# A change to a kernel

A Trainium2 kernel in raw Bass. Each change is traced through the code before it is run; then its result is given, and at the end why.

## The inputs

From the reference program:

~~~python
kernel_name = 'mk_vit_tower_d2_tok_img256_r4_8f6474'
~~~

The reference program's inputs, by name, type and shape:

~~~text
x: float32 [128, 1, 64, 1000]
L0_tok_weight: float32 [1600, 64]
L0_tok_bias: float32 [64]
L0_attn_Wq: float32 [64, 64]
L0_attn_Wk: float32 [64, 64]
L0_attn_Wv: float32 [64, 64]
L0_attn_Wo: float32 [64, 64]
L0_ffn_router_w1: float32 [64, 32]
L0_ffn_router_b1: float32 [32]
L0_ffn_router_w2: float32 [32, 6]
L0_ffn_router_b2: float32 [6]
L0_ffn_expert_w1: float32 [6, 64, 64]
L0_ffn_expert_b1: float32 [6, 64]
L0_ffn_expert_w2: float32 [6, 64, 64]
L0_ffn_expert_b2: float32 [6, 64]
L0_ffn_expert_w3: float32 [6, 64, 64]
L0_ffn_expert_b3: float32 [6, 64]
L1_attn_Wq_comp: float32 [64, 64]
L1_attn_Wkv_comp: float32 [64, 64]
L1_attn_Wqc: float32 [64, 48]
L1_attn_Wqr: float32 [64, 16]
L1_attn_Wkc: float32 [64, 48]
L1_attn_Wkr: float32 [64, 16]
L1_attn_Wv: float32 [64, 64]
L1_ffn_router_w: float32 [8, 64]
L1_ffn_w1: float32 [8, 64, 64]
L1_ffn_b1: float32 [8, 64]
L1_ffn_w2: float32 [8, 64, 64]
L1_ffn_b2: float32 [8, 64]
~~~

## The kernel

This version passes the check below. Parts that the changes do not touch are left out, as marked.

~~~python
from contextlib import ExitStack
import concourse.bass as bass
import numpy as np
from concourse import mybir
F32 = mybir.dt.float32
F32R = mybir.dt.float32r
BF16 = mybir.dt.bfloat16
ALU = mybir.AluOpType
ACT = mybir.ActivationFunctionType
AX_X = mybir.AxisListType.X
B = 128
R = 64
T = 1000
PW, SW = 25, 12
L = (T - PW) // SW + 1
D = 64
G = 8
NG = B // G
NPAIR = G // 2
HALF = NPAIR * L
E0, E1 = 6, 8
EP = 8
RH = 32
ROPE0 = 48
EPS = 1e-5
BIG = 1e30
NR = 9 * EP
# ... lines 28 to 33 stand in the diff
def constants():
    l = np.arange(L)
    count = np.maximum(l, 1).astype(np.float32)
    relu_mask = (l[:, None] <= l[None, :]).astype(np.float32) / count[None, :]
    causal_bias = np.where(l[None, :] <= l[:, None], 0.0, -BIG).astype(np.float32)
    half = (D - ROPE0) // 2
    theta = (np.float32(1.0) / np.power(np.float32(10000.0), np.arange(half, dtype=np.float32) / np.float32(half))).astype(np.float32)
    angle = (np.arange(L, dtype=np.float32)[:, None] * theta[None, :]).astype(np.float32)
    cos, sin = np.cos(angle).astype(np.float32), np.sin(angle).astype(np.float32)
    rope_c, rope_s = np.ones((2, D, L), np.float32), np.zeros((2, D, L), np.float32)
    for i in range(half):
        rope_c[:, ROPE0 + 2 * i] = rope_c[:, ROPE0 + 2 * i + 1] = cos[:, i]
        rope_s[:, ROPE0 + 2 * i] = -sin[:, i]
        rope_s[:, ROPE0 + 2 * i + 1] = sin[:, i]
    out = {
        "c_ident": np.eye(128, dtype=np.float32),
        "c_relu_mask": relu_mask,
        "c_causal_bias": causal_bias,
        "c_rope_c": rope_c.reshape(2 * D, L),
        "c_rope_s": rope_s.reshape(2 * D, L),
    }
    for tag, E in (("0", E0), ("1", E1)):
        sel = np.zeros((3, 3, EP, E // 2, 2, D), np.float32)
        part = np.zeros((3, 3, EP, 3), np.float32)
        for e in range(E):
            sel[:, 0, e, e // 2, e % 2, :] = 1.0
        for j in range(3):
            part[:, j, :, j] = 1.0
        out["c_sel" + tag] = sel.reshape(9 * EP, E // 2 * 2 * D)
        out["c_part" + tag] = part.reshape(9 * EP, 3)
        out["c_first" + tag] = np.tile((E - np.arange(E)).astype(np.float32), (L, 1))
    return out
def in_groups(step, first=0):
    for g in range(first, NG):
        step(g)
def exists(g):
    return 0 <= g < NG
def wait(eng, sem, value):
    if value > 0:
        eng.wait_ge(sem, value)
class Chain:
    def __init__(self, eng, sem):
        self.eng, self.sem, self.k = eng, sem, 0
    def mark(self, ins):
        ins.then_inc(self.sem, 1)
        self.k += 1
    def settle(self):
        if self.k:
            self.eng.wait_ge(self.sem, self.k)
    def __call__(self, ins):
        self.mark(ins)
        self.settle()
class Tiles:
    pass
def slots(t, g):
    return t[:, g * G:g * G + G, :]
def slot(t, g, b):
    return t[:, g * G + b, :]
def column(t, g, b):
    return t[:, g * G + b:g * G + b + 1]
def build(nc, A, out):
    with ExitStack() as ctx:
        def sb(name, shape, dt=F32):
            return ctx.enter_context(nc.sbuf_tensor(name, shape, dt))
        banks = [ctx.enter_context(nc.psum_tensor(f"bank{i}", [128, 512], F32)) for i in range(8)]
        h = sb("h", [L, B, D])
        stats = sb("stats", [L, B, 6])
        mean = sb("mean", [L, B])
        rstd = sb("rstd", [L, B])
        tmp = sb("tmp", [L, 3, B])
        centred = sb("centred", [L, G, D])
        ident = sb("ident", [128, 128])
        ident16 = sb("ident16", [128, 128], BF16)
        def sem(name):
            return ctx.enter_context(nc.semaphore(name))
        attn = [relu_weights(nc, A, sb, sem, ident), rope_weights(nc, A, sb, sem, ident)]
        moe = [moe_weights(nc, A, sb, sem, layer) for layer in (0, 1)]
        shared = (h, stats, mean, rstd, tmp, centred)
        xn_once = [sb(f"xn_once{p}", [L, G * D]) for p in range(3)]
        norm = [LayerNorm(sem, "ln0", shared, xn_once, False, False)]
        stage_patches(nc, A, banks, h, stats, ident, ident16, attn, moe, norm[0])
        xn_twice = [sb(f"xn_twice{p}", [L, G * 2 * D]) for p in range(3)]
        norm += [LayerNorm(sem, f"ln{i}", shared, xn_twice if i % 2 else xn_once, i % 2 == 1, i == 1) for i in (1, 2, 3)]
        Z = zeroed_tiles(sb, sem)
        stage_relu_attention(nc, banks, h, stats, ident, attn[0], norm[0], norm[1], Z)
        stage_moe(nc, banks, h, stats, ident, ident16, 0, moe[0], norm[1], norm[2], Z, None)
        stage_rope_attention(nc, banks, h, stats, ident, attn[1], norm[2], norm[3], Z)
        stage_moe(nc, banks, h, stats, ident, ident16, 1, moe[1], norm[3], None, Z, out)
def zeroed_tiles(sb, sem):
    Z = Tiles()
    Z.z = [sb(f"z{p}", [128, NPAIR, 2, L]) for p in (0, 1)]
    Z.v = [sb(f"v{p}", [128, NPAIR * 2 * D]) for p in range(4)]
    Z.pt = [sb(f"pt{p}", [128, G, L]) for p in (0, 1)]
    Z.cp = sb("cp", [L, 2 * G, 3, 3, EP], BF16)
    Z.ct = [sb(f"ct{p}", [128, G, L], BF16) for p in (0, 1)]
    Z.rh = sb("rh", [128, G, L])
    Z.pool_cleared, Z.dve_cleared = sem("z_pool_cleared"), sem("z_dve_cleared")
    return Z
def stage_patches(nc, A, banks, h, stats, ident, ident16, attn, moe, following):
    with ExitStack() as ctx:
        def sb(name, shape, dt=F32):
            return ctx.enter_context(nc.sbuf_tensor(name, shape, dt))
        def sem(name):
# ... lines 137 to 149 stand in the diff
        stored = sem("patches_stored")
        own = sem("patches_own")
        sum_bank = [banks[0:2], banks[2:4]]
# ... lines 153 to 158 stand in the diff
                def load(g):
                    for q in (0, 1):
                        sp.dma_start(image[g % 3][:, 2 * q:2 * q + 2, :], x[:, NPAIR * g + 2 * q:NPAIR * g + 2 * q + 2, :]).then_inc(loaded[g % 3][q], 16)
                for g in range(3):
# ... lines 163 to 186 stand in the diff
                    for s in (0, 1):
                        act.activation(fm[u % 2][s][:], sum_bank[u % 2][s][:, 0:HALF], ACT.Gelu, bias=bias[:]).then_inc(activated, 1)
                    for W in LOAD_IN.get(u, ()):
                        (*attn, *moe)[W].load(act)
                    for g in (2 * u, 2 * u + 1):
# ... lines 192 to 198 stand in the diff
                    if u >= 1:
                        pe.wait_ge(stored, u)
                    for s in (0, 1):
                        pe.wait_ge(activated, 2 * u + 1 + s)
# ... lines 203 to 229 stand in the diff
                    if u in MULTIPLY_IN:
                        k = MULTIPLY_IN.index(u)
                        for i in (0, 1):
                            attn[i].multiply(pe, k, banks[6 + i])
# ... lines 234 to 247 stand in the diff
                        ins = dve.tensor_copy(h[:, UNIT * u + s:UNIT * u + UNIT:2, :], turn_bank[s][0:L, :].rearrange("p (b d) -> p b d", d=D))
                    ins.then_inc(stored, 1)
                def statistics(g):
# ... lines 251 to 264 stand in the diff
                        statistics(2 * u - 1)
                    if u in MULTIPLY_IN:
                        k = MULTIPLY_IN.index(u)
                        for i in (0, 1):
                            attn[i].place(dve, k, banks[6 + i])
                    if u in PREPARE_IN:
                        moe[PREPARE_IN.index(u)].prepare(dve)
                    for g in (2 * u, 2 * u + 1):
                        LayerNorm.after_dve(dve, g, None, following)
                store(NU - 1)
                statistics(NG - 2)
class LayerNorm:
    def __init__(self, sem, name, shared, xn, doubled, delay):
        self.h, self.stats, self.mean, self.rstd, self.tmp, self.centred = shared
        self.doubled = doubled
        self.xn = xn
        self.delay = delay
        self.own, self.varied = sem(name + "_own"), sem(name + "_varied")
        self.rooted, self.scaled = sem(name + "_rooted"), sem(name + "_scaled")
        self.shifted, self.normed = sem(name + "_shifted"), sem(name + "_normed")
        self.k = 0
    def link(self, dve, ins):
        self.k += 1
        ins.then_inc(self.own, 1)
        dve.wait_ge(self.own, self.k)
    def vary(self, dve, half):
        cols = slice(half * B // 2, (half + 1) * B // 2)
        even, odd = self.stats[:, cols, 1], self.stats[:, cols, 4]
        var, d, q = (self.tmp[:, i, cols] for i in range(3))
        n = D // 2
        self.link(dve, dve.tensor_tensor(d, even, odd, ALU.subtract))
        self.link(dve, dve.scalar_tensor_tensor(var, d, float(n * n) / D / D, d, ALU.mult, ALU.mult))
        self.link(dve, dve.tensor_tensor(q, self.stats[:, cols, 2], self.stats[:, cols, 5], ALU.add))
        self.link(dve, dve.scalar_tensor_tensor(var, q, 1.0 / D, var, ALU.mult, ALU.add))
        dve.tensor_scalar(var, var, EPS, None, ALU.add).then_inc(self.varied, 1)
        self.link(dve, dve.tensor_tensor(d, even, odd, ALU.add))
        self.link(dve, dve.tensor_scalar(self.mean[:, cols], d, 0.5, None, ALU.mult))
    def root(self, act, half):
        cols = slice(half * B // 2, (half + 1) * B // 2)
        act.wait_ge(self.varied, half + 1)
        act.activation(self.rstd[:, cols], self.tmp[:, 0, cols], ACT.Sqrt).then_inc(self.rooted, 1)
    def invert(self, dve, half):
        cols = slice(half * B // 2, (half + 1) * B // 2)
        var, d, q = (self.tmp[:, i, cols] for i in range(3))
        rstd = self.rstd[:, cols]
        dve.wait_ge(self.varied, half + 1)
        dve.wait_ge(self.rooted, half + 1)
        self.link(dve, dve.reciprocal(d, rstd))
        self.link(dve, dve.tensor_tensor(q, d, d, ALU.mult))
        self.link(dve, dve.tensor_tensor(q, q, var, ALU.mult))
        self.link(dve, dve.tensor_scalar(q, q, -0.5, 1.5, ALU.mult, ALU.add))
        dve.tensor_tensor(rstd, d, q, ALU.mult).then_inc(self.scaled, 1)
    def rows(self, g):
        t = self.xn[g % 3][:]
        return t.rearrange("p (b a d) -> p b a d", a=2, d=D) if self.doubled else t.rearrange("p (b d) -> p b d", d=D)
    def normalise(self, pool, g):
        pool.wait_ge(self.scaled, 2 if g >= NG // 2 else 1)
        wait(pool, self.normed, g)
        mean, rstd = (t[:, G * g:G * g + G].unsqueeze(2) for t in (self.mean, self.rstd))
        pool.tensor_tensor(self.centred[:], slots(self.h, g), mean.broadcast_to([L, G, D]), ALU.subtract).then_inc(self.shifted, 1)
        pool.wait_ge(self.shifted, g + 1)
        if self.doubled:
            pool.tensor_tensor(self.rows(g), self.centred[:].unsqueeze(2).broadcast_to([L, G, 2, D]),
                               rstd.unsqueeze(3).broadcast_to([L, G, 2, D]), ALU.mult).then_inc(self.normed, 1)
        else:
            pool.tensor_tensor(self.rows(g), self.centred[:], rstd.broadcast_to([L, G, D]), ALU.mult).then_inc(self.normed, 1)
    @staticmethod
    def after_dve(dve, g, mine, following):
        if mine is not None and g == 0:
            for b in range(G):
                ins = dve.bn_stats(slot(mine.stats, NG - 1, b), slot(mine.h, NG - 1, b))
            mine.link(dve, ins)
        if mine is not None and g == 1:
            mine.vary(dve, 1)
        if mine is not None and g == 2 + mine.delay:
            mine.invert(dve, 1)
        if following is not None and g == 10:
            if mine is not None:
                dve.wait_ge(mine.normed, NG // 2)
            following.vary(dve, 0)
# ... lines 345 to 352 left out
def relu_weights(nc, A, sb, sem, ident):
# ... lines 354 to 359 left out
    loaded, cleared, in_bank, placed = sem("ra_loaded"), sem("ra_cleared"), sem("ra_in_bank"), sem("ra_placed")
    def clear(pool):
        for t in (W.qk, W.vo):
            pool.memset(t[:], 0.0).then_inc(cleared, 1)
    def load(eng):
        for i, n in enumerate(("L0_attn_Wq", "L0_attn_Wk", "L0_attn_Wv", "L0_attn_Wo")):
            eng.dma_start(raw[:, i, :], A[n]).then_inc(loaded, 16)
        eng.dma_start(W.mask[:], A["c_relu_mask"]).then_inc(loaded, 16)
    def multiply(pe, k, bank):
        if k == 0:
            pe.wait_ge(loaded, 5 * 16)
# ... lines 371 to 378 left out
    def place(dve, k, bank):
        dve.wait_ge(cleared, 2)
# ... lines 381 to 388 left out
def rope_weights(nc, A, sb, sem, ident):
# ... lines 390 to 396 left out
    loaded, cleared, in_bank, placed = sem("sa_loaded"), sem("sa_cleared"), sem("sa_in_bank"), sem("sa_placed")
    def clear(pool):
        pool.memset(W.w[:], 0.0).then_inc(cleared, 1)
    def load(eng):
        for i, n in enumerate(("L1_attn_Wq_comp", "L1_attn_Wkv_comp")):
            eng.dma_start(comp[:, i, :], A[n]).then_inc(loaded, 16)
        for i, n in enumerate(("L1_attn_Wqc", "L1_attn_Wkc")):
            eng.dma_start(heads[:, i, 0:ROPE0], A[n]).then_inc(loaded, 16)
        for i, n in enumerate(("L1_attn_Wqr", "L1_attn_Wkr")):
            eng.dma_start(heads[:, i, ROPE0:D], A[n]).then_inc(loaded, 16)
        eng.dma_start(heads[:, 2, :], A["L1_attn_Wv"]).then_inc(loaded, 16)
        eng.dma_start(W.rope[:, 0, :], A["c_rope_c"]).then_inc(loaded, 16)
        eng.dma_start(W.rope[:, 1, :], A["c_rope_s"]).then_inc(loaded, 16)
        eng.dma_start(W.bias[:], A["c_causal_bias"]).then_inc(loaded, 16)
    def multiply(pe, k, bank):
        if k == 0:
            pe.wait_ge(loaded, 10 * 16)
# ... lines 414 to 422 left out
    def place(dve, k, bank):
# ... lines 424 to 427 left out
        dve.wait_ge(cleared, 1)
        for s in (0, 1):
            rows, cols = slice(s * D, (s + 1) * D), slice(s * D, (s + 1) * D)
            for i, at in ((0, 0), (1, 1), (2, 4)):
                dve.tensor_copy(W.w[rows, at, cols], bank[rows, D * i:D * i + D])
# ... lines 433 to 437 left out
def stage_relu_attention(nc, banks, h, stats, ident, W, mine, following, Z):
    with ExitStack() as ctx:
        def sb(name, shape, dt=F32):
            return ctx.enter_context(nc.sbuf_tensor(name, shape, dt))
        def sem(name):
            return ctx.enter_context(nc.semaphore("ra_" + name))
# ... lines 444 to 457 left out
        with nc.Block() as block:
# ... lines 459 to 477 left out
            def _(act):
                def copy_x(g):
                    act.wait_ge(x_turned, g + 1)
                    act.activation(xt[g % 2][:], x_bank[:, 0:HALF], ACT.Copy).then_inc(x_ready, 1)
                def copy_qv(g):
# ... lines 483 to 486 left out
                    for s in (0, 1):
                        rows = slice(s * D, (s + 1) * D)
                        act.activation(qz[g % 2][rows, :, s, :], q_bank[rows, 0:HALF].rearrange("p (j l) -> p j l", l=L), ACT.Copy).then_inc(q_ready, 1)
# ... lines 490 to 493 left out
                    act.activation(v[g % 3][0:L, :], v_bank[0:L, :], ACT.Copy).then_inc(v_ready, 1)
# ... lines 495 to 505 left out
            def _(pe):
                def turn(g):
                    pe.wait_ge(normed, g + 1)
                    wait(pe, x_ready, g)
                    for j in range(NPAIR):
                        mm = pe.transpose(x_bank[:, L * j:L * j + L], mine.rows(g)[:, 2 * j:2 * j + 2, :], ident[0:L, 0:L])
                    mm.then_inc(x_turned, 1)
                def project(g):
# ... lines 514 to 517 left out
                    for j in range(NPAIR):
# ... lines 519 to 547 left out
            def _(dve):
# ... lines 549 to 558 left out
                def step(g):
                    for c in (0, 1):
                        dve.wait_ge(scored, 2 * g + 1 + c)
                        wait(dve, mixed, g - 1)
                        dve.scalar_tensor_tensor(
                            pt[g % 2][0:L, NPAIR * c:NPAIR * c + NPAIR, :], s_bank[c][0:L, 0:HALF].rearrange("p (b l) -> p b l", l=L), 0.0,
                            W.mask[:].unsqueeze(1).broadcast_to([L, NPAIR, L]), ALU.max, ALU.mult).then_inc(weighed, 1)
# ... lines 566 to 573 left out
def stage_rope_attention(nc, banks, h, stats, ident, W, mine, following, Z):
    with ExitStack() as ctx:
        def sb(name, shape, dt=F32):
            return ctx.enter_context(nc.sbuf_tensor(name, shape, dt))
        def sem(name):
            return ctx.enter_context(nc.semaphore("sa_" + name))
        w, rope, bias = W.w, W.rope, W.bias
        xt = [sb(f"sa_xt{p}", [128, HALF]) for p in (0, 1)]
        turn_c = sb("sa_turn_c", [128, 2, NPAIR, L])
        turn_s = sb("sa_turn_s", [128, 2, NPAIR, L])
        q = [sb(f"sa_q{p}", [128, NPAIR, L]) for p in (0, 1)]
# ... lines 585 to 618 left out
        with nc.Block() as block:
            @block.gpsimd
            def _(pool):
# ... lines 622 to 625 left out
                def rotate(g):
# ... lines 627 to 633 left out
                    for s in (0, 1):
                        ins = pool.tensor_tensor(kz[p][s * D:(s + 1) * D, :, s, :], turn_c[s * D:(s + 1) * D, 1],
                                                 turn_s[s * D:(s + 1) * D, 1], ALU.add)
                        ins.then_inc(rotated, 1)
# ... lines 638 to 648 left out
            def _(act):
                def copy_x(g):
                    act.wait_ge(x_turned, g + 1)
                    act.activation(xt[g % 2][:], xo_bank[:, 0:HALF], ACT.Copy).then_inc(x_ready, 1)
                def copy_v(g):
                    act.wait_ge(v_done, g + 1)
                    wait(act, mixed, g - 3)
                    act.activation(v[g % 4][0:L, :], v_bank[0:L, :], ACT.Copy).then_inc(v_ready, 1)
                def copy_p(g):
                    act.wait_ge(p_turned, g + 1)
                    wait(act, mixed, g - 1)
                    for c in (0, 1):
                        act.activation(pt[g % 2][0:L, NPAIR * c:NPAIR * c + NPAIR, :], p_bank[c][0:L, 0:HALF].rearrange("p (b l) -> p b l", l=L),
                                       ACT.Copy).then_inc(p_ready, 1)
# ... lines 663 to 687 left out
            def _(pe):
                def turn(g):
# ... lines 690 to 692 left out
                    for j in range(NPAIR):
# ... lines 694 to 707 left out
                def project_v(g):
                    wait(pe, v_ready, g)
                    for j in range(NPAIR):
# ... lines 711 to 720 left out
                def turn_p(g):
                    pe.wait_ge(sin_done, min(g + 3, NG))
                    pe.wait_ge(raised, G * g + G)
                    for b in range(G):
                        mm = pe.transpose(p_bank[b // NPAIR][0:L, L * (b % NPAIR):L * (b % NPAIR) + L], prob[g % 2][:, b, :], ident[0:L, 0:L])
# ... lines 726 to 760 left out
            def _(dve):
                def rope_parts(g):
                    dve.wait_ge(qk_done, g + 1)
                    wait(dve, rotated, 3 * g)
                    for i in (0, 1):
                        ins = dve.tensor_tensor(turn_c[:, i], qk_bank[i][:, 0:HALF].rearrange("p (j l) -> p j l", l=L),
                                                rope[:, 0, :].unsqueeze(1).broadcast_to([128, NPAIR, L]), ALU.mult)
                    ins.then_inc(cos_done, 1)
                    dve.wait_ge(sw_done, g + 1)
                    for i in (0, 1):
                        ins = dve.tensor_tensor(turn_s[:, i], sw_bank[i][:, 0:HALF].rearrange("p (j l) -> p j l", l=L),
                                                rope[:, 1, :].unsqueeze(1).broadcast_to([128, NPAIR, L]), ALU.mult)
                    ins.then_inc(sin_done, 1)
                def mask(g):
                    for c in (0, 1):
                        dve.wait_ge(scored, 2 * g + 1 + c)
                        dve.tensor_tensor(masked[g % 2][:, NPAIR * c:NPAIR * c + NPAIR, :], s_bank[c][0:L, 0:HALF].rearrange("p (b l) -> p b l", l=L),
                                          bias[:].unsqueeze(1).broadcast_to([L, NPAIR, L]), ALU.add).then_inc(biased, 1)
# ... lines 779 to 812 left out
def moe_weights(nc, A, sb, sem, layer):
    last = layer == 1
    E = E1 if last else E0
# ... lines 816 to 832 left out
    W.part = sb(tag + "part", [NR, 3])
# ... lines 834 to 841 left out
    W.loaded, W.cleared, W.prepared = sem(tag + "loaded"), sem(tag + "cleared"), sem(tag + "prepared")
    zeroed = (W.wr_raw, W.bo, W.bo_raw, W.sel) + (() if last else (W.w2, W.wr2))
    W.n_loads, W.n_prepared = 0, 14
    def clear(pool):
        for i, t in enumerate(zeroed):
            pool.memset(t[:], 0.0).then_inc(W.cleared, 1)
            pool.wait_ge(W.cleared, i + 1)
    def load(eng):
        def get(dst, src):
            W.n_loads += 1
            eng.dma_start(dst, src).then_inc(W.loaded, 16)
        w_in, b_in = A["L1_ffn_w1" if last else "L0_ffn_expert_w1"], A["L1_ffn_b1" if last else "L0_ffn_expert_b1"]
        w_out, b_out = A["L1_ffn_w2" if last else "L0_ffn_expert_w3"], A["L1_ffn_b2" if last else "L0_ffn_expert_b3"]
        eng.wait_ge(W.cleared, len(zeroed))
        with nc.allow_non_contiguous_dma(reason="small biases"):
# ... lines 857 to 862 left out
            get(W.part[:], A[f"c_part{layer}"])
# ... lines 864 to 878 left out
    def prepare(dve):
        done = 0
        def link(ins):
            nonlocal done
            done += 1
            ins.then_inc(W.prepared, 1)
            dve.wait_ge(W.prepared, done)
        dve.wait_ge(W.loaded, W.n_loads * 16)
        for raw, hi, lo in ((W.w1_raw, W.w1_hi, W.w1_lo),) + (() if last else ((W.wr_raw, W.wr_hi, W.wr_lo),)):
            link(dve.tensor_copy(hi[:], raw[:]))
            link(dve.tensor_tensor(lo[:], raw[:], hi[:].bitcast(F32), ALU.subtract))
# ... lines 890 to 893 left out
        for j in range(3):
            src = W.bo_raw if j == 0 else W.bo_rest
            link(dve.tensor_copy(W.bo_part[:], src[:]))
            if j == 0:
                link(dve.tensor_scalar(W.bo_sum[:], W.bo_part[:], W.part[:, j:j + 1], None, ALU.mult))
            else:
                link(dve.scalar_tensor_tensor(W.bo_sum[:], W.bo_part[:], W.part[:, j:j + 1], W.bo_sum[:], ALU.mult, ALU.add))
            if j < 2:
                link(dve.tensor_tensor(W.bo_rest[:], src[:], W.bo_part[:], ALU.subtract))
# ... lines 903 to 906 left out
def stage_moe(nc, banks, h, stats, ident, ident16, layer, W, mine, following, Z, out):
    last = layer == 1
    E = E1 if last else E0
# ... lines 910 to 923 left out
    with ExitStack() as ctx:
        def sb(name, shape, dt=F32):
            return ctx.enter_context(nc.sbuf_tensor(f"m{layer}_{name}", shape, dt))
        def sem(name):
            return ctx.enter_context(nc.semaphore(f"m{layer}_{name}"))
# ... lines 929 to 972 left out
        with nc.Block() as block:
            @block.sync
            def _(sp):
                if last:
                    dst = out.rearrange("b l d -> l b d")
                    def step(g):
                        sp.wait_ge(added, g + 1)
                        sp.dma_start(dst[:, G * g:G * g + G, :], fin[g % 2][:]).then_inc(sent[g % 2], 16)
                    in_groups(step)
                    for p in (0, 1):
                        sp.wait_ge(sent[p], NG // 2 * 16)
# ... lines 984 to 1002 left out
            def _(act):
                def high(f):
                    for c in (0, 1):
# ... lines 1006 to 1008 left out
                        act.activation(xs[f % len(xs)][:, NPAIR * c:NPAIR * c + NPAIR, :], front(f)[c][:, 0:HALF].rearrange("p (b l) -> p b l", l=L),
                                       ACT.Copy).then_inc(x_high, 1)
                def router_hidden(f):
                    for c in (0, 1):
                        act.wait_ge(r_done, 2 * f + 1 + c)
                        wait(act, routed, f)
                        act.activation(rh[0:RH, NPAIR * c:NPAIR * c + NPAIR, :], front(f)[c][0:RH, 0:HALF].rearrange("p (b l) -> p b l", l=L),
# ... lines 1016 to 1025 left out
                def combine(g):
                    act.wait_ge(c_turned, g + 1)
                    wait(act, o_done, g - 1)
                    act.activation(ct[g % 2][0:NR, :, :], a_bank[1][0:NR, 0:G * L // 2].bitcast(BF16).rearrange("p (b l) -> p b l", l=L),
                                   ACT.Copy).then_inc(c_ready, 1)
# ... lines 1031 to 1041 left out
                def output(g):
                    act.wait_ge(o_done, g + 1)
                    wait(act, o_turned, g)
                    act.activation(osb[:], o_bank[:, 0:HALF], ACT.Copy).then_inc(o_ready, 1)
# ... lines 1046 to 1085 left out
            def _(pe):
                def turn(f):
# ... lines 1088 to 1091 left out
                    for c in (0, 1):
                        for j in range(NPAIR):
                            b = NPAIR * c + j
                            mm = pe.transpose(front(f)[c][:, L * j:L * j + L], mine.rows(f)[:, b].rearrange("p a d -> p (a d)"), ident[0:L, 0:L])
                        mm.then_inc(x_turned, 1)
                def router(f):
                    for c in (0, 1):
                        pe.wait_ge(x_ready, 2 * f + 1 + c)
                        x = xs[f % len(xs)][:, NPAIR * c:NPAIR * c + NPAIR, :]
# ... lines 1101 to 1120 left out
                def layer1(g, u):
# ... lines 1122 to 1124 left out
                    x = xs[g % len(xs)][:, NPAIR * c:NPAIR * c + NPAIR, :]
# ... lines 1126 to 1128 left out
                def spread(g, u):
# ... lines 1130 to 1133 left out
                    pe.matmul(cb_bank[n % len(cb_bank)][:, 0:HALF], W.sel[:, 128 * k:128 * k + 128], ct[g % 2][:, NPAIR * c:NPAIR * c + NPAIR, :],
# ... lines 1135 to 1147 left out
                def finish_sum(g):
                    sum_pair(g, NP - 1)
                    for c in (0, 1):
                        mm = pe.matmul(o_bank[c * D:(c + 1) * D, 0:HALF], W.bo[:], ct[g % 2][:, NPAIR * c:NPAIR * c + NPAIR, :],
                                       start=False, stop=True)
                    mm.then_inc(o_done, 1)
                def turn_output(g):
# ... lines 1155 to 1162 left out
                    for j in range(NPAIR):
# ... lines 1164 to 1210 left out
            def _(dve):
                ch = Chain(dve, chain)
                def low(f):
                    for c in (0, 1):
                        dve.wait_ge(x_high, 2 * f + 1 + c)
                        x = xs[f % len(xs)][D:128, NPAIR * c:NPAIR * c + NPAIR, :]
# ... lines 1217 to 1232 left out
                def route(n, k):
                    src = lg[n % 2] if last else ev
                    second = small[:, 2, :]
                    ch.settle()
                    if k == 0:
                        dve.wait_ge(lg_read, 2 * n + 2)
                        if last:
                            ch(dve.tensor_reduce(small[:, 0, :], src[:], AX_X, ALU.max))
                            ch(dve.tensor_tensor(src[:], src[:], wide(small[:, 0, :]), ALU.subtract))
                            ch(dve.scalar_tensor_tensor(idx[:], src[:], 0.0, firsts, ALU.is_ge, ALU.mult))
# ... lines 1243 to 1248 left out
                    if k == 1:
# ... lines 1250 to 1252 left out
                        ch(dve.scalar_tensor_tensor(rest[:], s1[:], off, src[:], ALU.mult, ALU.add))
                        ins = dve.tensor_reduce(second, rest[:], AX_X, ALU.max)
                        if last:
                            ins.then_inc(exp_in, 1)
                            dve.wait_ge(exp_in, n + 1)
                        else:
                            ch(ins)
# ... lines 1260 to 1278 left out
                    if k >= 5:
                        i = k - 5
                        wait(dve, c_turned, 2 * n)
                        ins = dve.tensor_copy(cp[:, :, i, :, 0:E], (cw if i == 0 else rest)[:].unsqueeze(2).broadcast_to([L, 2 * G, 3, E]))
                        if i == 2:
                            ins.then_inc(cp_ready, 1)
                        else:
                            ch(ins)
                            ch.mark(dve.tensor_tensor(rest[:], (rest if i else cw)[:], cp[:, :, i, 0, 0:E], ALU.subtract))
                def weigh(g, u):
# ... lines 1289 to 1293 left out
                    src = h1 if last else h2
                    dve.tensor_tensor(hm[u][:], cb_bank[n % len(cb_bank)][:, 0:HALF], src[n % RING][:], ALU.mult).then_inc(hm_ready, 1)
                def residual(g):
                    p = g % 2
                    dve.wait_ge(o_turned, g + 1)
                    src = a_bank[1][0:L, :].rearrange("p (j c d) -> p c j d", c=2, d=D)
                    for c in (0, 1):
                        here = h[:, G * g + NPAIR * c:G * g + NPAIR * c + NPAIR, :]
                        dst = here
                        if last:
# ... lines 1304 to 1307 left out
                            dst = fin[p][:, NPAIR * c:NPAIR * c + NPAIR, :]
                        ins = dve.tensor_tensor(dst, src[:, c], here, ALU.add)
                        if c == 1:
                            ins.then_inc(added, 1)
# ... lines 1312 to 1373 left out
~~~

## The check

Each version is built for the chip and then run in the instruction-level simulator with its race detector on. The run must end, and the outputs must be finite and agree with the reference within bounds. A version can fail by a data race, a semaphore race, a deadlock, NaN or inf, wrong values, a read of memory that it has not written, or a refusal by the build. The simulator fills memory that was never written with NaN and refuses most reads of bytes that still belong to an earlier tile. The race detector takes semaphore waits and drains, with what follows from them, as order. Queue order serves between TensorE's matmuls and transposes, except in the row-tile case below; on another engine it does not order a compute instruction's write after an earlier compute instruction's read, whatever the distance. It also counts as data races, when nothing orders them, two engines on one PSUM bank and 32-partition quadrant, reads included; two matmuls from different row tiles of one tiling mode into one bank and quadrant; and two Pool instructions in which different Q7 cores both read or both write the same 16 partitions, the cores being counted from each operand's start partition. A wait on an engine's compute instruction covers its earlier compute instructions. Most reads of SBUF or PSUM bytes last written under another tensor's name are refused, padding included.

## Change 1, to the kernel above

~~~diff
--- before.py
+++ after.py
@@ -28,6 +28,7 @@
 UNIT = 16
 NU = B // UNIT
 NBLOCK = L + (PW - 1) // SW
+NCH = PW // 2 + 1
 LOAD_IN, MULTIPLY_IN, PREPARE_IN = {0: (0, 1), 1: (2,), 2: (3,)}, (2, 3), (4, 5)
 RING = 4
 AHEAD = 3
@@ -137,13 +138,13 @@
             return ctx.enter_context(nc.semaphore(name))
         x = A["x"].rearrange("(k s) o r t -> (s o r) k t", s=2)
         image = [sb(f"image{p}", [128, NPAIR, T]) for p in range(3)]
-        cols = [sb(f"cols{p}", [128, SW, UNIT // 2, NBLOCK]) for p in (0, 1)]
-        weight = sb("tok_weight", [128, PW, D])
+        cols = [sb(f"cols{p}", [128, SW // 2, 2, UNIT // 2, NBLOCK]) for p in (0, 1)]
+        weight = sb("tok_weight", [128, NCH, D])
         bias = sb("tok_bias", [128, 1])
         fm = [[sb(f"tok_fm{p}{s}", [128, HALF]) for s in (0, 1)] for p in (0, 1)]
         loaded = [[sem(f"image_loaded{p}{q}") for q in (0, 1)] for p in range(3)]
         weights, consts = sem("weights_loaded"), sem("consts_loaded")
-        parted = sem("image_parted")
+        parted, crossed, cleared = sem("image_parted"), sem("image_crossed"), sem("tok_cleared")
         summed = sem("patches_summed")
         activated = sem("patches_activated")
         turned = sem("patches_turned")
@@ -153,6 +154,12 @@
         turn_bank = banks[4:6]
         w = A["L0_tok_weight"].rearrange("(r c) d -> r c d", c=PW)
         b1 = A["L0_tok_bias"].rearrange("(d a) -> d a", a=1)
+        S = SW // 2
+        def pieces(g):
+            return min(2 * g, g + 2)
+        def blocks(g, q0, q1, s):
+            v = image[g % 3][s * R:(s + 1) * R, 2 * q0:2 * q1 + 2, 0:(NBLOCK - 1) * SW]
+            return v.rearrange("p k (m c) -> p c k m", c=SW)
         with nc.Block() as block:
             @block.sync
             def _(sp):
@@ -163,24 +170,44 @@
                     load(g)
                 def step(g):
                     if exists(g + 3):
-                        sp.wait_ge(parted, 2 * g + 2)
+                        sp.wait_ge(parted, pieces(g + 1))
+                        sp.wait_ge(crossed, pieces(g + 1))
                         load(g + 3)
                 in_groups(step)
             @block.gpsimd
             def _(pool):
+                for p in (0, 1):
+                    pool.memset(cols[p][R:128, 0, :, :, NBLOCK - 1:NBLOCK], 0.0).then_inc(cleared, 1)
+                    pool.wait_ge(cleared, p + 1)
+                pool.memset(weight[R:128, NCH - 1:NCH, :], 0.0).then_inc(cleared, 1)
+                pool.wait_ge(cleared, 3)
                 for W in (*attn, *moe):
                     W.clear(pool)
                 for f in range(AHEAD):
                     following.normalise(pool, f)
             @block.scalar
             def _(act):
-                for s in (0, 1):
-                    act.dma_start(weight[s * R:(s + 1) * R, :, :], w).then_inc(weights, 16)
+                for lo, c in ((0, 0), (S, SW)):
+                    for a in (0, 1):
+                        act.dma_start(weight[a * R:(a + 1) * R, lo:lo + S, :], w[:, c + S * a:c + S * a + S, :]).then_inc(weights, 16)
+                act.dma_start(weight[0:R, NCH - 1:NCH, :], w[:, PW - 1:PW, :]).then_inc(weights, 16)
                 for s in (0, 1):
                     act.dma_start(bias[s * D:(s + 1) * D, :], b1).then_inc(consts, 16)
                 act.dma_start(ident[:], A["c_ident"]).then_inc(consts, 16)
+                def cross(g, q0, q1):
+                    act.wait_ge(loaded[g % 3][q0], g // 3 * 16 + 16)
+                    act.wait_ge(loaded[g % 3][q1], g // 3 * 16 + 16)
+                    if g >= 4:
+                        act.wait_ge(summed, g // 2 - 1)
+                    k = NPAIR * (g % 2) + 2 * q0
+                    act.activation(cols[g // 2 % 2][0:R, :, 1, k:k + 2 * (q1 - q0) + 2, 0:NBLOCK - 1], blocks(g, q0, q1, 1)[:, 0:S], ACT.Copy).then_inc(crossed, 1)
+                for g, q in ((0, 0), (0, 1), (1, 0), (1, 1)):
+                    cross(g, q, q)
                 act.wait_ge(consts, 3 * 16)
                 for u in range(NU):
+                    if u + 1 < NU:
+                        cross(2 * u + 2, 0, 1)
+                        cross(2 * u + 3, 0, 1)
                     act.wait_ge(summed, u + 1)
                     if u >= 2:
                         act.wait_ge(turned, u - 1)
@@ -192,7 +219,8 @@
                         LayerNorm.after_act(act, g, None, following)
             @block.tensor
             def _(pe):
-                pe.wait_ge(weights, 2 * 16)
+                pe.wait_ge(weights, 5 * 16)
+                pe.wait_ge(cleared, 3)
                 def turn(u):
                     if u == 0:
                         pe.wait_ge(consts, 3 * 16)
@@ -203,27 +231,29 @@
                         for j in range(NPAIR):
                             mm = pe.transpose(turn_bank[s][0:L, 128 * j:128 * j + 128], fm[u % 2][s][:, L * j:L * j + L], ident[:])
                     mm.then_inc(turned, 1)
-                def window(u, c, s, t, j0, j1):
-                    m = c // SW
-                    return pe.matmul(sum_bank[u % 2][s][t * D:(t + 1) * D, L * j0:L * j1], weight[s * R:(s + 1) * R, c, :],
-                                     cols[u % 2][s * R:(s + 1) * R, c % SW, 2 * j0 + t:2 * j1:2, m:m + L],
-                                     start=(c == 0), stop=(c == PW - 1))
+                def window(u, n, s, t, j0, j1):
+                    m = n // S
+                    return pe.matmul(sum_bank[u % 2][s][t * D:(t + 1) * D, L * j0:L * j1], weight[:, n, :],
+                                     cols[u % 2][:, n % S, s, 2 * j0 + t:2 * j1:2, m:m + L],
+                                     start=(n == 0), stop=(n == NCH - 1))
                 for u in range(NU):
                     if u == 0:
                         for j in range(NPAIR):
                             pe.wait_ge(parted, j + 1)
-                            for c in range(PW):
+                            pe.wait_ge(crossed, j + 1)
+                            for n in range(NCH):
                                 for s in (0, 1):
                                     for t in (0, 1):
-                                        mm = window(u, c, s, t, j, j + 1)
+                                        mm = window(u, n, s, t, j, j + 1)
                     else:
-                        pe.wait_ge(parted, 4 * u + 4)
+                        pe.wait_ge(parted, pieces(2 * u + 2))
+                        pe.wait_ge(crossed, pieces(2 * u + 2))
                         if u >= 2:
                             pe.wait_ge(activated, 2 * u - 2)
-                        for c in range(PW):
-                            for s in (0, 1):
+                        for s in (0, 1):
+                            for n in range(NCH):
                                 for t in (0, 1):
-                                    mm = window(u, c, s, t, 0, NPAIR)
+                                    mm = window(u, n, s, t, 0, NPAIR)
                     mm.then_inc(summed, 1)
                     if u >= 1:
                         turn(u - 1)
@@ -234,14 +264,21 @@
                 turn(NU - 1)
             @block.vector
             def _(dve):
-                def part(g, q):
-                    u, k = g // 2, NPAIR * (g % 2) + 2 * q
-                    dve.wait_ge(loaded[g % 3][q], g // 3 * 16 + 16)
+                def part(g, q0, q1):
+                    u, k = g // 2, NPAIR * (g % 2) + 2 * q0
+                    k1 = k + 2 * (q1 - q0) + 2
+                    dve.wait_ge(loaded[g % 3][q0], g // 3 * 16 + 16)
+                    dve.wait_ge(loaded[g % 3][q1], g // 3 * 16 + 16)
                     if u >= 2:
                         dve.wait_ge(summed, u - 1)
-                    src, dst = image[g % 3][:, 2 * q:2 * q + 2, :], cols[u % 2][:, :, k:k + 2, :]
-                    dve.tensor_copy(dst[:, :, :, 0:NBLOCK - 1], src[:, :, 0:(NBLOCK - 1) * SW].rearrange("p k (m c) -> p c k m", c=SW))
-                    dve.tensor_copy(dst[:, 0, :, NBLOCK - 1:NBLOCK], src[:, :, (NBLOCK - 1) * SW:(NBLOCK - 1) * SW + 1]).then_inc(parted, 1)
+                    dst = cols[u % 2]
+                    dve.tensor_copy(dst[0:R, :, 0, k:k1, 0:NBLOCK - 1], blocks(g, q0, q1, 0)[:, 0:S])
+                    for s in (0, 1):
+                        dve.tensor_copy(dst[R:128, :, s, k:k1, 0:NBLOCK - 1], blocks(g, q0, q1, s)[:, S:SW])
+                    for s in (0, 1):
+                        ins = dve.tensor_copy(dst[0:R, 0, s, k:k1, NBLOCK - 1:NBLOCK],
+                                              image[g % 3][s * R:(s + 1) * R, 2 * q0:2 * q1 + 2, (NBLOCK - 1) * SW:(NBLOCK - 1) * SW + 1])
+                    ins.then_inc(parted, 1)
                 def store(u):
                     dve.wait_ge(turned, u + 1)
                     for s in (0, 1):
@@ -251,14 +288,14 @@
                     dve.wait_ge(stored, g // 2 + 1)
                     for b in range(G):
                         dve.bn_stats(slot(stats, g, b), slot(h, g, b))
-                for i in range(4):
-                    part(i // 2, i % 2)
+                for g, q in ((0, 0), (0, 1), (1, 0), (1, 1)):
+                    part(g, q, q)
                 dve.wait_ge(consts, 3 * 16)
                 dve.tensor_copy(ident16[:], ident[:]).then_inc(own, 1)
                 for u in range(NU):
                     if u + 1 < NU:
-                        for i in range(4):
-                            part(2 * u + 2 + i // 2, i % 2)
+                        part(2 * u + 2, 0, 1)
+                        part(2 * u + 3, 0, 1)
                     if u >= 1:
                         store(u - 1)
                         statistics(2 * u - 2)
~~~

### Trace

1. Hunks in order.
- `NCH = PW // 2 + 1` = 13.
- `cols` becomes [128, 6, 2, 8, 84] and `weight` [128, 13, 64]. Semaphores `crossed` and `cleared` are new.
- `S` = 6, `pieces` and `blocks` are new helpers.
- sync: image reuse now waits `parted` and `crossed`.
- Pool: three memsets, two on `cols` and one on `weight`.
- Scalar: five weight DMAs; `cross` copies image rows 64..127 into `cols` rows 0..63.
- TensorE: `weights` 5*16, `cleared` 3, windows with 128 rows and 13 chunks.
- Vector: `part` makes five copies, over one or two quarters.

2. Sizes. L = 975//12 + 1 = 82, NBLOCK = 84, HALF = 328. Each `cols` held 12*8*84*4 = 32256 bytes and 6*2*8*84*4 is the same. `weight` falls from 6400 to 3328 bytes. Space shrinks, and tensors allocated outside the stage do not move.

3. Does the convolution still sum 25 taps? The weight DMAs with (lo, c) = (0, 0) put taps 0..5 in rows 0..63 and 6..11 in rows 64..127, chunks 0..5. With (6, 12) they put 12..17 and 18..23 in chunks 6..11. The fifth puts tap 24 in rows 0..63 of chunk 12; rows 64..127 of chunk 12 are zeroed by `pool.memset(weight[R:128, NCH - 1:NCH, :], 0.0)`. That is 25 taps, each once. Destinations are disjoint, and `weights` reaches 80, as the wait asks.

4. Do the moving operands match? Time is 12*m + c. `blocks` gives [64, 12, k, 83] from elements 0..995. Rows 0..63 of `cols` must hold c = 0..5 and rows 64..127 c = 6..11, for both parities s.
- s=0, c<6: vector, `dst[0:R, :, 0, ...]`.
- s=1, c<6: scalar, `cols[...][0:R, :, 1, ...]`.
- c>=6, both s: vector, `dst[R:128, :, s, ...]` from `[:, S:SW]`.

Chunk n uses slot n%6 at m = n//6. For n = 7, m = 1: upper tap is 12 + 1 = 13, lower 12 + 7 = 19. Chunk 7 holds taps 12+1 and 18+1, which agree.

5. Is any read byte unwritten? Blocks 0..82 are written for every slot. m = 0 reads 0..81 and m = 1 reads 1..82. Only n = 12 has m = 2, slot 0, blocks 2..83. Block 83 in rows 0..63 comes from element 996 for both s; in rows 64..127 it comes from `pool.memset(cols[p][R:128, 0, :, :, NBLOCK - 1:NBLOCK], 0.0)`, which no later copy overwrites. Blocks 2..82 of the lower half are finite and meet zero weights. Slots 1..5 of block 83 are never read. So there is no NaN source here.

6. Shapes. With q0=0, q1=1: image k 0:4, `cols` k to k+4 with k = 0 or 4. Source [64, 6, 4, 83], destination [64, 6, 4, 83]: three free dimensions, as in the removed copy. For first-unit pieces the k count is 2. Nothing runs past 8 or 1000.

7. Are the partition moves legal? Copies go 64→0 on scalar and vector, and 0→64 on vector, each with a single tensor input. The Trainium skill's page on VectorE concerns two SBUF inputs in different quadrants for its hang; a one-input copy is never such an instruction. A start quadrant for the output differing from the input's merely holds the instruction in that model. Starts 0 and 64 with 64 partitions fit, and dim 0 steps one row.

8. Matmul legality: weight [128, 64] against moving [128, 4, 82], output partitions t*64 to t*64+63. This is a 128-row by 64-column tile. The two t values are column tiles of one bank, and the row tiles of the old version are gone. As the Trainium skill's PSUM page says, different column tiles may use one bank with disjoint partitions; it is different row tiles that collide.

9. Accumulation flags. In unit 0, piece j runs all 13 chunks for (s, t) before piece j+1 issues its start. That start clears bits of bank × two quadrants, but piece j's sum is finished and only bits are cleared. The interleaved (s, t) groups use different banks or different quadrants. In later units s is outermost, with one group per (s, t). The last matmul carries `summed`, and TensorE completes in order.

10. Counts. `pieces`: 0→0, 1→2, 2→4, 3→5, 4→6, 16→18. Groups 0 and 1 give two increments each, later groups one, on both `parted` and `crossed`. Unit 0 waits j+1: piece j writes k = 2j, 2j+1, and `window` reads k = 2j+t. Unit 1 waits 6 = groups 0..3. Unit 7 waits 18, the final total.

11. Image reuse. `load(g + 3)` overwrites `image[g % 3]` after both counts reach `pieces(g + 1)`, hence groups 0..g. The `parted` increment sits on the last of five vector copies and covers the earlier four. Each `loaded[p][q]` has one DMA in flight, because the next is behind both readers; no wait on it can be met by a different increment.

12. `cols` reuse. Vector unit u waits `summed` u-1; scalar, for g >= 4, waits g//2 - 1, the same. At g = 4 that is 1: unit 0 finished reading `cols[0]`. Correct for g = 15: 6, units 0..5, and unit 5 was the last user of `cols[1]`. Vector and scalar write disjoint bytes of rows 0..63 (index s 0 against 1, and block 83 apart from 0..82).

13. Pool neighbours. Cores count from the operand's start, so a memset at partition 64 and a following one at 0 use different cores on the same partitions. `pool.wait_ge(cleared, p + 1)` and `pool.wait_ge(cleared, 3)` close each before the next, including `W.clear`. TensorE waits `cleared` 3.

14. Deadlock? Scalar iteration u does `cross` for 2u+2 and 2u+3 first. Loads of those need groups up to 2u, done in iteration u-1 or the prologue, and `summed` >= u. Then it waits `summed` u+1: unit u needs `crossed` pieces(2u+2), from iteration u-1. For u=0: cross(3) needs group 0 freed, which both prologues do. Middle, u=5: cross(13) needs load 13, after groups 0..10; vector did 10 and 11 at its iteration 4 start. Vector's store(4) needs turn(4), after unit 5, fed by scalar iteration 4. Last, u=7: no `cross`; unit 7 was fed in iteration 6. `after_act` is left out; `vary(dve, 0)` at g = 10 waits on nothing in scalar beyond these, so a root wait there is met.

15. PSUM sharing: Gelu reads `sum_bank[u%2]` while TensorE fills the other pair; reuse waits `activated` 2u-2, both halves of unit u-2. The ACT Copy takes no pointer bias and Copy is filler in every table set.

16. Weighing: no fault found. The riskiest new access is the scalar write into `cols` rows 0..63 two units later, closed by `act.wait_ge(summed, g // 2 - 1)`. The zero block 83 is closed by the Pool memset and `pe.wait_ge(cleared, 3)`. The forecast is a pass; what remains is the unseen `after_act` and hardware-rule checks on the partition-shifted copies.

Verdict before the run: it passes the check (chance of passing: 89 in 100).

### Result

The version passed the check. It also gave the right result on a Trainium2 chip.

## Why change 1 passed

A near version failed with a data race:

~~~text
RaceCondition: Serialization hazard (Pool instruction with Q7 core 0 writing SBUF partitions 64-79 then Pool instruction with Q7 core 4 writing SBUF partitions 64-79): the earlier instruction is Pool instruction #7 and engine Pool is only synchronized with Pool instructions through #4 when the current instruction issues; two Q7 cores both reading, or both writing, the same 16 SBUF partitions at the same time can corrupt data and hang the Pool engine (seen on trn2 hardware). Make the Pool engine wait for the earlier instruction's completion before it issues the current one.
Earlier instruction:
[cut]
~~~

From that version to this one:

~~~diff
--- before.py
+++ after.py
@@ -179,5 +179,7 @@
                 for p in (0, 1):
                     pool.memset(cols[p][R:128, 0, :, :, NBLOCK - 1:NBLOCK], 0.0).then_inc(cleared, 1)
+                    pool.wait_ge(cleared, p + 1)
                 pool.memset(weight[R:128, NCH - 1:NCH, :], 0.0).then_inc(cleared, 1)
+                pool.wait_ge(cleared, 3)
                 for W in (*attn, *moe):
                     W.clear(pool)
~~~

The easiest place to break was the Pool queue. The change adds three memsets on partitions 64 to 127, two on `cols[p][R:128, ...]` and one on `weight[R:128, ...]`, ahead of `W.clear(pool)`, whose first memset is on a tensor of the attention weights. In a Pool compute instruction the Q7 cores are counted from the operand's start partition, so core 0 writes 64-79 in the new memsets, while in an instruction starting at 0 core 4 writes them. The Trainium skill's GPSIMD page says consecutive Pool instructions are not a barrier between cores, so program order does not help.

The line that keeps it right is `pool.wait_ge(cleared, 3)`, which holds Pool until all three memsets are done. The near version lacked it and the `p + 1` waits. Its message names Pool instruction #7, core 0, writing 64-79, then core 4 writing the same, with Pool synchronized only through #4. The pair is likely the `weight` memset and the first memset of `W.clear`; the message does not name the tensors. A version with only the last wait was not run.

The rule comes from the message. The data path is also sound: 25 taps are each placed once in 13 chunks, and block 83 of the lower half is zeroed before `pe.wait_ge(cleared, 3)` lets TensorE read it.

The trace in hindsight. The forecast was right. Step 13 decided it: it saw that a start at 64 and a start at 0 put different cores on the same partitions, and closed it with the two waits that the near version lacks.

Step 7 misstates one point: in the model it cites, a one-input copy is held when its input or its output starts in another quadrant than the last read from, or the last write to, that memory, not when its output and its input start in different quadrants. The verdict does not rest on it. Recounted: taps 6+6+6+6+1 = 25, `weights` 5*16 = 80, `pieces` 0, 2, 4, 5, 6 and 18 at 16.

Step 14 rested in part on a guess about the left-out `after_act`. The run settles that wait, and the chip run settles the doubt in step 16 about the partition-shifted copies. Step 16 named the `cols` reuse as the riskiest access, though the near version shows the Pool order failing.

To carry over. When a change adds a Pool instruction on a partition slice that does not start at 0, compare its start partition with those of its neighbours on the Pool queue, and look for a wait on its completion before the next instruction that touches the same partitions from another start.
